# A change to a kernel

A Trainium2 kernel in raw Bass. Each change is traced through the code before it is run; then its result is given, and at the end why.

## The inputs

From the reference program:

~~~python
kernel_name = 'mk_perceiver_d4_seqx_r4_7a2e2a'
~~~

The reference program's inputs, by name, type and shape:

~~~text
x: float32 [8, 64, 256]
ctx_1024: float32 [8, 1601, 256]
mask_BxS2_if1: int32 [8, 1601]
L0_xattn_gamma_media: float32 [256]
L0_xattn_beta_media: float32 [256]
L0_xattn_gamma_lat: float32 [256]
L0_xattn_beta_lat: float32 [256]
L0_xattn_Wq: float32 [256, 1024]
L0_xattn_bq: float32 [1024]
L0_xattn_Wkv: float32 [256, 2048]
L0_xattn_bkv: float32 [2048]
L0_xattn_Wo: float32 [1024, 256]
L0_xattn_bo: float32 [256]
L0_attn_ln1_w: float32 [4, 256]
L0_attn_ln1_b: float32 [4, 256]
L0_attn_attn_w: float32 [4, 256, 768]
L0_attn_attn_b: float32 [4, 768]
L0_attn_aproj_w: float32 [4, 256, 256]
L0_attn_aproj_b: float32 [4, 256]
L0_attn_ln2_w: float32 [4, 256]
L0_attn_ln2_b: float32 [4, 256]
L0_attn_fc_w: float32 [4, 256, 1024]
L0_attn_fc_b: float32 [4, 1024]
L0_attn_mproj_w: float32 [4, 1024, 256]
L0_attn_mproj_b: float32 [4, 256]
L0_ffn_gate_w: float32 [256, 8]
L0_ffn_gate_b: float32 [8]
L0_ffn_sw1: float32 [1, 256, 512]
L0_ffn_sb1: float32 [1, 512]
L0_ffn_sw2: float32 [1, 256, 256]
L0_ffn_sb2: float32 [1, 256]
L0_ffn_rw1: float32 [8, 256, 512]
L0_ffn_rb1: float32 [8, 512]
L0_ffn_rw2: float32 [8, 256, 256]
L0_ffn_rb2: float32 [8, 256]
L1_xattn_Wq: float32 [256, 256]
L1_xattn_Wk: float32 [256, 256]
L1_xattn_Wv: float32 [256, 256]
L1_xattn_Wo: float32 [256, 256]
L1_attn_Wq: float32 [256, 256]
L1_attn_Wk: float32 [256, 64]
L1_attn_Wv: float32 [256, 64]
L1_attn_Wo: float32 [256, 256]
L1_ffn_router_kernel_DE: float32 [256, 8]
L1_ffn_kernel_gating_EDF: float32 [8, 256, 512]
L1_ffn_kernel_up_EDF: float32 [8, 256, 512]
L1_ffn_kernel_down_EFD: float32 [8, 512, 256]
L2_xattn_Wq: float32 [256, 256]
L2_xattn_Wo: float32 [256, 256]
L2_attn_Wq: float32 [256, 256]
L2_attn_Wk: float32 [256, 256]
L2_attn_Wv: float32 [256, 256]
L2_attn_Wff: float32 [256, 256]
L2_attn_bff: float32 [256]
L2_ffn_switch_w: float32 [256, 8]
L2_ffn_switch_b: float32 [8]
L2_ffn_w1: float32 [8, 256, 1024]
L2_ffn_b1: float32 [8, 1024]
L2_ffn_w2: float32 [8, 1024, 256]
L2_ffn_b2: float32 [8, 256]
L3_xattn_Wq: float32 [256, 256]
L3_xattn_bq: float32 [256]
L3_xattn_Wk: float32 [256, 256]
L3_xattn_bk: float32 [256]
L3_xattn_Wv: float32 [256, 256]
L3_xattn_bv: float32 [256]
L3_xattn_Wo: float32 [256, 256]
L3_xattn_bo: float32 [256]
L3_attn_Wd: float32 [2, 256, 64]
L3_attn_bd: float32 [2, 64]
L3_attn_Wi: float32 [2, 256, 64]
L3_attn_bi: float32 [2, 64]
L3_attn_A_log: float32 [2, 64]
L3_attn_Wo: float32 [2, 64, 256]
L3_attn_bo: float32 [2, 256]
L3_attn_Ws: float32 [2, 64, 256]
L3_attn_bs: float32 [2, 256]
L3_attn_gamma: float32 [256]
L3_attn_beta: float32 [256]
L3_ffn_rw: float32 [8, 256]
L3_ffn_rb: float32 [8]
L3_ffn_w1: float32 [8, 256, 1024]
L3_ffn_b1: float32 [8, 1024]
L3_ffn_w2: float32 [8, 1024, 256]
L3_ffn_b2: float32 [8, 256]
L3_ffn_sw1: float32 [256, 1024]
L3_ffn_sb1: float32 [1024]
L3_ffn_sw2: float32 [1024, 256]
L3_ffn_sb2: float32 [256]
~~~

## The kernel

This version passes the check below. Parts that the changes do not touch are left out, as marked.

~~~python
from contextlib import ExitStack
import numpy as np
import concourse.bass as bass
from concourse import mybir
F32 = mybir.dt.float32
F32R = mybir.dt.float32r
I32 = mybir.dt.int32
ALU = mybir.AluOpType
ACT = mybir.ActivationFunctionType
AX = mybir.AxisListType
ds = bass.ds
P = 128
B, S, D = 8, 64, 256
N = B * S
T = N // P
K2 = D // P
# ... lines 17 to 25 left out
LAYERS = 4
# ... lines 27 to 39 left out
ROWS = dict(bo0=D, aproj_b=LAYERS * D, mproj_b=LAYERS * D, gate_b=E, switch_b=E, router_b=E, bff2=D, bo3=D)
# ... lines 41 to 46 left out
def program(nc, A, out):
    with ExitStack() as ctx:
        def sb(name, shape, dt=F32):
            return ctx.enter_context(nc.sbuf_tensor(name, shape, dt))
        def sem(name):
            return ctx.enter_context(nc.semaphore(name))
# ... lines 53 to 59 left out
        hT = sb("hT", [P, K2, N])
# ... lines 61 to 74 left out
        w1 = [sb(f"w1_{i}", [P, K2, 1024]) for i in range(2)]
        w2 = [sb(f"w2_{i}", [P, 8, D]) for i in range(2)]
# ... lines 77 to 115 left out
        THREE = (("hi", "hi"), ("hi", "lo"), ("lo", "hi"))
# ... lines 117 to 120 left out
        stage_done = sem("stage_done")
        inputs_loaded = sem("inputs_loaded")
        stored = sem("stored")
        ones_ready = sem("ones_ready")
        ln_var, ln_std, ln_norm, ln_turned, ln_kept = (sem(n) for n in ("ln_var", "ln_std", "ln_norm", "ln_turned",
                                                                        "ln_kept"))
        wp_loaded = [sem("wp_loaded0"), sem("wp_loaded1")]
        ffn_w = [sem("ffn_w0"), sem("ffn_w1")]
        hid_psum, silu_ready, hid_ready = sem("hid_psum"), sem("silu_ready"), sem("hid_ready")
        y_psum, y_used = sem("y_psum"), sem("y_used")
        x0_loaded = sem("x_weights_loaded")
        bulk_loaded = [sem(f"bulk_loaded{i}") for i in range(6)]
        latent_keys_loaded = sem("latent_keys_loaded")
        lw_loaded = sem("layer_weights_loaded")
        def ln_dve(dve, s, n, src, dst, scale=None, bias=None):
# ... lines 136 to 146 left out
            for t in range(T):
                dve.tensor_scalar(dst[:, t, :], src[:, t, :], ln_mv[:, t, 0:1], ln_rs[:, t:t + 1],
                                  ALU.subtract, ALU.mult).then_inc(ln_norm, 1)
            for half in range(2):
                w = slice(half * 2 * P, (half + 1) * 2 * P)
                dve.wait_ge(ln_turned, 2 * n + half + 1)
                if scale is None:
                    ins = dve.tensor_copy(hT[:, 1, w], ps[:, 2 * half + 1, 0:2 * P])
                else:
                    ins = dve.tensor_scalar(hT[:, 1, w], ps[:, 2 * half + 1, 0:2 * P], scale(1), bias(1),
                                            ALU.mult, ALU.add)
            ins.then_inc(ln_kept, 1)
        def ln_act(act, s, n, scale=None, bias=None, then=ACT.Exp):
# ... lines 160 to 165 left out
            for half in range(2):
                w = slice(half * 2 * P, (half + 1) * 2 * P)
                act.wait_ge(ln_turned, 2 * n + half + 1)
                if scale is None:
                    act.activation(hT[:, 0, w], ps[:, 2 * half, 0:2 * P], ACT.Copy)
                else:
                    act.activation(hT[:, 0, w], ps[:, 2 * half, 0:2 * P], ACT.Identity, bias=bias(0), scale=scale(0))
# ... lines 173 to 175 left out
            pe.wait_ge(stage_done, s)
            for t in range(T):
                pe.wait_ge(ln_norm, 4 * n + t + 1)
                for k in range(K2):
                    ins = pe.transpose(ps[:, 2 * (t // 2) + k, (t % 2) * P:(t % 2 + 1) * P],
                                       src[:, t, k * P:(k + 1) * P], ident)
                if t % 2:
                    ins.then_inc(ln_turned, 1)
        def own(v):
            return v.bitcast(F32)
# ... lines 186 to 193 stand in the diff
        ffn_w2 = {"lo": w_rounded[:, 2 * W1N:3 * W1N].rearrange("p (k n) -> p k n", k=8),
                  "hi": w_rounded[:, 3 * W1N:4 * W1N].rearrange("p (k n) -> p k n", k=8)}
# ... lines 196 to 233 stand in the diff
                    for n, (i, h_) in enumerate(terms):
                        ins = pe.matmul(bank(4 + t, D), ffn_h[h_][:, m, t * P:(t + 1) * P], ffn_w2[i][:, m, :],
                                        start=False, stop=(m == nh - 1 and n == 2))
# ... lines 237 to 258 stand in the diff
                dve.tensor_tensor(acc[:, t, :], bank(4 + t, D), acc[:, t, :], ALU.add).then_inc(y_used, 1)
            dve.drain()
        MSEM = [sem("moe_" + n) for n in ("logits_psum", "shifted", "exp", "cw_ready", "cwT_psum", "cwT_ready",
                                          "base_psum", "w1_split", "w2_split", "x_high", "x_split", "w1_high",
                                          "w2_high")]
        class Moe:
            def __init__(self, name, experts, nh, func, glu, router, rbias, rule, b1, b2, m0, c0, h0, g0, loads0):
                self.m0 = m0
                self.name, self.experts, self.nh, self.func, self.glu = name, experts, nh, func, glu
                self.router, self.rbias, self.rule, self.b1, self.b2 = router, rbias, rule, b1, b2
                self.c0, self.h0, self.g0, self.loads0 = c0, h0, g0, loads0
                (self.logits_ready, self.shifted, self.expd, self.cw_ready, self.cwT_psum, self.cwT_ready,
                 self.base_psum, self.w1_split, self.w2_split, self.x_high, self.x_split, self.w1_high,
# ... lines 272 to 283 left out
                self.hT = {"hi": hT_hi, "lo": hT_lo}
                self.w1 = ({"hi": a_hi, "lo": a_lo}, {"hi": b_hi, "lo": b_lo})
                self.w2 = ({"hi": c_hi, "lo": c_lo}, {"hi": d_hi, "lo": d_lo})
                self.hid = {"hi": hid_hi, "lo": hid_lo}
# ... lines 288 to 295 left out
            def first_layer(self, e, part):
                return self.w1[e % 2][part][:, :, 0:self.width]
            def second_layer(self, e, part):
                return self.w2[e % 2][part][:, 0:self.nh, :]
            def sp(self, sp, sources):
                sp.wait_ge(y_psum, 4 * self.c0)
                for e in range(self.experts):
# ... lines 303 to 305 left out
                    ffn_load(sp, e % 2, *sources(e, e % 2))
# ... lines 307 to 319 left out
            def pe(self, pe, s):
                pe.wait_ge(stage_done, s)
                for t in range(T):
# ... lines 323 to 325 left out
                    for k in range(K2):
                        ins = pe.matmul(o, hT[:, k, t * P:(t + 1) * P], routers[:, self.router, k, :],
# ... lines 328 to 330 left out
                for e in range(self.experts):
                    c, h, g, loads = self.counts(e)
                    nh, w, w2 = self.nh, self.w1[e % 2], self.w2[e % 2]
                    depth = 2 if self.glu else 4
                    pe.wait_ge(self.w1_split, self.m0 + e + 1)
                    for j in range(nh):
                        pe.wait_ge(hid_ready, h + (j - depth + 1))
                        for bk, m in ((2 * (j % 2), j), (2 * (j % 2) + 1, nh + j)) if self.glu else ((j % 4, j),):
                            for n, (ii, jj) in enumerate(THREE):
                                for k in range(K2):
                                    ins = pe.matmul(bank(bk), w[ii][:, k, m * P:(m + 1) * P], self.hT[jj][:, k, :],
                                                    start=(n == 0 and k == 0), stop=(n == 2 and k == K2 - 1))
                        ins.then_inc(hid_psum, 1)
# ... lines 344 to 349 left out
                    for m in range(nh):
                        pe.wait_ge(hid_ready, h + (m + 1))
                        for t in range(T):
                            if m == 0:
                                pe.wait_ge(y_used, 4 * c - 4 + t + 1)
                            for n, (ii, jj) in enumerate(THREE):
                                ins = pe.matmul(bank(4 + t, D), self.hid[ii][:, m, t * P:(t + 1) * P],
                                                w2[jj][:, m, :], start=(m == 0 and n == 0),
                                                stop=(m == nh - 1 and n == 2))
                            if m == nh - 1:
                                ins.then_inc(y_psum, 1)
            def act_weights(self, act, e):
                c, h, g, loads = self.counts(e)
                act.wait_ge(ffn_w[e % 2], 48 * loads)
                act.activation(self.first_layer(e, "hi"), w1[e % 2][:, :, 0:self.width], ACT.Copy)\
                    .then_inc(self.w1_high, 1)
                act.activation(self.second_layer(e, "hi"), w2[e % 2][:, 0:self.nh, :], ACT.Copy)\
                    .then_inc(self.w2_high, 1)
            def dve_weights(self, dve, e):
                dve.wait_ge(self.w1_high, self.m0 + e + 1)
                dve.tensor_tensor(self.first_layer(e, "lo"), w1[e % 2][:, :, 0:self.width],
                                  own(self.first_layer(e, "hi")), ALU.subtract).then_inc(self.w1_split, 1)
                dve.wait_ge(self.w2_high, self.m0 + e + 1)
                dve.tensor_tensor(self.second_layer(e, "lo"), w2[e % 2][:, 0:self.nh, :],
                                  own(self.second_layer(e, "hi")), ALU.subtract).then_inc(self.w2_split, 1)
            def act(self, act, s):
                act.wait_ge(stage_done, s)
                act.activation(self.hT["hi"], hT[:, :, :], ACT.Copy).then_inc(self.x_high, 1)
# ... lines 378 to 383 left out
                for e in range(self.experts):
                    c, h, g, loads = self.counts(e)
                    for j in range(self.nh):
                        bias = dict(bias=self.b1_col(e, j)) if self.b1 else {}
                        act.wait_ge(hid_ready, h + (j - 1))
                        act.wait_ge(hid_psum, h + (j + 1))
# ... lines 390 to 415 left out
            def dve(self, dve, s):
                bc = lambda v: v.unsqueeze(2).to_broadcast([P, T, E])
                dve.wait_ge(stage_done, s)
                dve.wait_ge(self.x_high, self.o + 1)
                dve.tensor_tensor(self.hT["lo"], hT[:, :, :], own(self.hT["hi"]), ALU.subtract)\
# ... lines 421 to 426 left out
                dve.tensor_tensor(self.lg, logits, bc(self.mx), ALU.subtract).then_inc(self.shifted, 1)
# ... lines 428 to 449 left out
                if self.rule == "renormalised":
                    dve.tensor_tensor(self.m2, self.m2, self.mx, ALU.subtract)
# ... lines 452 to 465 left out
                for e in range(self.experts):
                    c, h, g, loads = self.counts(e)
                    for j in range(self.nh):
                        high, low = self.hid["hi"][:, j, :], self.hid["lo"][:, j, :]
# ... lines 470 to 483 left out
                        dve.tensor_tensor(low, full, own(high), ALU.subtract).then_inc(hid_ready, 1)
# ... lines 485 to 488 left out
                    for t in range(T):
                        dve.wait_ge(y_psum, 4 * c + t + 1)
# ... lines 491 to 495 left out
        LNAMES = ("q_psum", "q_ready", "k_psum", "k_ready", "v_psum", "v_ready", "scores_psum", "shifted", "exp",
                  "recip", "normed", "pT_psum", "pT_ready", "o_psum", "oT_ready", "y_psum", "v_zeroed", "row_ready",
                  "row_psum", "mask_ready")
        LSEM = {n: sem("local_" + n) for n in LNAMES}
        class Local:
# ... lines 501 to 548 left out
            def pe(self, pe, s):
# ... lines 550 to 555 left out
                for g in range(K2):
                    for k in range(K2):
                        ins = pe.matmul(bank(g), W[:, 0, k, g * P:(g + 1) * P], hT[:, k, :], start=(k == 0),
# ... lines 559 to 596 left out
            def act_turned(self, act, p):
                act.wait_ge(self.pT_psum, 8 * self.order + p + 1)
                act.activation(self.pT[:, p, :], bank(self.at(p)), ACT.Copy).then_inc(self.pT_ready, 1)
            def act(self, act, s):
                o = self.order
                act.wait_ge(stage_done, s)
                for g in range(K2):
                    act.wait_ge(self.q_psum, 2 * o + g + 1)
                    for hh in range(2):
                        ins = act.activation(self.qbd[:, g, :, hh, :], bank(g).rearrange("p (b q) -> p b q", b=B),
                                             ACT.Copy, scale=const(self.scale)[:, hh:hh + 1])
                    ins.then_inc(self.q_ready, 1)
                act.wait_ge(self.v_zeroed, o + 1)
                for i in range(4):
                    if i % 2 == 0:
                        act.wait_ge(self.v_psum, 2 * o + i // 2 + 1)
                    act.activation(self.v[:, i, :].rearrange("p (a c d) -> p a c d", a=8, d=HD)[:, :, 0:4:3, :],
                                   ps[:, 4 + i // 2, (i % 2) * D:(i % 2 + 1) * D]
                                   .rearrange("p (a c d) -> p a c d", a=8, d=HD), ACT.Copy).then_inc(self.v_ready, 1)
# ... lines 616 to 622 left out
                for g in range(K2):
                    act.wait_ge(self.o_psum, 2 * o + g + 1)
                    for par in range(2):
                        act.activation(self.oT[:, g, :].rearrange("p (i a q) -> p i a q", a=2, q=S)[:, :, par, :],
                                       bank(self.out(g, par), D).rearrange("p (i q) -> p i q", q=S), ACT.Copy)\
# ... lines 628 to 641 left out
            def dve(self, dve, s):
# ... lines 643 to 658 left out
                for p in range(8):
# ... lines 660 to 664 left out
                    dve.tensor_tensor(self.sm[:, p, :].rearrange("p (b k) -> p b k", b=B), scores,
                                      self.mx[:, p, :].unsqueeze(2).to_broadcast([P, B, S]), ALU.subtract)\
# ... lines 667 to 674 left out
        UNIT = [sem("unit_" + n) for n in ("scores_psum", "max_ready", "exp_done", "pT_psum", "pT_by_act",
# ... lines 676 to 678 left out
        class Cross:
# ... lines 680 to 685 left out
            def __init__(self, order, slot, loads, biased, shared):
                self.order, self.slot, self.loads, self.biased, self.shared = order, slot, loads, biased, shared
                self.nj = H // 2
                names = ("weights_split", "q_psum", "q_split", "q_blocks", "ctx_loaded", "x_high", "x_low", "k_psum",
                         "k_high", "k_low", "v_psum", "v_kept", "pv_psum", "pv_copied", "rows_psum", "rows_taken", "oT_final",
                         "y_psum", "v_ones", "k_kept")
                if not XSEM:
                    XSEM.update({n: sem("cross_" + n) for n in names})
# ... lines 694 to 708 left out
                self.xT = {"hi": xhi, "lo": xlo}
                self.q = {"hi": qhi, "lo": qlo}
                self.w = {"hi": whi, "lo": wlo}
# ... lines 712 to 901 left out
                pool.tensor_copy(self.xT["hi"][:, :, a:a + w], self.ctx[:, :, a:a + w]).then_inc(self.x_hi, 1)
            def pool_x_low(self, pool, c):
                pool.drain()
                a, w = self.span(c, "k")
                pool.tensor_tensor(self.xT["lo"][:, :, a:a + w], self.ctx[:, :, a:a + w],
                                   own(self.xT["hi"])[:, :, a:a + w], ALU.subtract).then_inc(self.x_lo, 1)
# ... lines 908 to 936 left out
            def pool(self, pool, s):
# ... lines 938 to 940 left out
                pool.tensor_copy(self.w["hi"], kv)
                pool.drain()
                pool.tensor_tensor(self.w["lo"], kv, own(self.w["hi"]), ALU.subtract).then_inc(self.w_ready, 1)
# ... lines 944 to 970 left out
            def act_k(self, act, b, m, c, at):
# ... lines 972 to 981 left out
                else:
                    act.activation(o, i, ACT.Copy).then_inc(self.k_kept, 1)
# ... lines 984 to 1015 left out
            def act_turn(self, act, J):
                for c in (0, 1):
                    act.wait_ge(self.pT_psum, 4 * J + c + 1)
                    o, i = self.turned(J, c)
                    act.activation(o, i, ACT.Copy).then_inc(self.pT_act, 1)
# ... lines 1021 to 1025 left out
            def act_rows(self, act, b):
                act.wait_ge(self.pv_psum, self.U(b) + 1)
                act.activation(self.acc, bank(6), ACT.Copy).then_inc(self.pv_copied, 1)
# ... lines 1029 to 1053 left out
            def dve_x(self, dve, b, c):
                a, w = self.span(c, "k")
                dve.wait_ge(self.x_hi, 4 * self.U(b) + c + 1)
                dve.tensor_tensor(self.xT["lo"][:, :, a:a + w], self.ctx[:, :, a:a + w],
                                  own(self.xT["hi"])[:, :, a:a + w], ALU.subtract).then_inc(self.x_lo, 1)
            def dve_k(self, dve, c):
# ... lines 1060 to 1062 left out
                for half in range(2):
                    rows_, other = slice(64 * half, 64 * half + 64), slice(64 - 64 * half, 128 - 64 * half)
                    ins = dve.tensor_tensor(self.stacks[other, half, a:a + w], self.kept[n % 2][rows_, 0:w],
                                            own(self.stacks)[rows_, half, a:a + w], ALU.subtract)
# ... lines 1067 to 1086 left out
            def dve(self, dve, s):
# ... lines 1088 to 1090 left out
                for quad in range(4):
# ... lines 1092 to 1098 left out
                    dve.tensor_copy(self.q["hi"][:, quad, :], qf)
                    dve.drain()
                    dve.tensor_tensor(self.q["lo"][:, quad, :], qf, own(self.q["hi"])[:, quad, :], ALU.subtract)\
# ... lines 1102 to 1129 left out
        class First:
# ... lines 1131 to 1137 left out
            def __init__(self):
                self.nj = H0 // 2
                names = ("q_psum", "q_kept", "qp_psum", "qp_copied", "q_split", "var", "std", "norm", "gained",
                         "x_psum", "x_high", "x_low", "rows_psum", "rows_kept", "latents", "affine",
                         "o_psum", "o_taken", "u_psum", "u_kept", "heads_psum", "heads_by_act", "heads_by_dve",
                         "y_psum", "pads")
                (self.q_psum, self.q_kept, self.qp_psum, self.qp_copied, self.q_split, self.var, self.std, self.norm,
                 self.gained, self.x_psum, self.x_hi, self.x_lo, self.rows_psum, self.rows_kept, self.latents,
                 self.affine, self.o_psum, self.o_taken, self.u_psum, self.u_kept, self.oh_psum, self.oh_act, self.oh_dve,
                 self.y_ps, self.pads) = (sem("x0_" + n) for n in names)
# ... lines 1148 to 1154 left out
                self.xT = ({"hi": xs[0], "lo": xs[1]}, {"hi": xs[2], "lo": xs[3]})
# ... lines 1156 to 1169 left out
                self.q = ({"hi": part(0), "lo": part(1)}, {"hi": part(2), "lo": part(3)})
                self.rows = x0
                self.o = hn
            def sp(self, sp, ctx_rows):
                sp.dma_start(self.wq, A["Wq0"].rearrange("(k p) n -> p k n", p=P)).then_inc(x0_loaded, 16)
                self.sp_ctx(sp, ctx_rows, 0)
                sp.dma_start(self.g_row, A["g_media_row"].to_broadcast([P, D])).then_inc(self.affine, 16)
                sp.dma_start(self.wkT, A["Wk0T"].rearrange("(h p) n -> p h n", p=P)).then_inc(x0_loaded, 16)
# ... lines 1178 to 1186 left out
                sp.dma_start(self.wv, A["Wv0"].rearrange("(k p) n -> p k n", p=P)).then_inc(x0_loaded, 16)
                sp.dma_start(self.wo, A["Wo0"].rearrange("(h p) n -> p h n", p=P)).then_inc(x0_loaded, 16)
# ... lines 1189 to 1199 left out
            def pool_pads(self, pool, i):
                for part in ("hi", "lo"):
                    pool.memset(own(self.xT[i][part])[:, :, self.WIDE - 1], 0.0)
                pool.drain().then_inc(self.pads, 1)
            def pool(self, pool):
                self.pool_pads(pool, 0)
                pool.wait_ge(self.affine, 16)
                for b in range(B):
# ... lines 1208 to 1221 left out
                    high, low = (self.q[b % 2][i].rearrange("p k (h q) -> p (k h) q", q=S) for i in ("hi", "lo"))
                    pool.tensor_copy(high, src)
                    pool.drain()
                    pool.tensor_tensor(low, src, own(high), ALU.subtract).then_inc(self.q_split, 1)
# ... lines 1226 to 1280 left out
            def pe(self, pe, s):
                pe.wait_ge(stage_done, s)
                pe.wait_ge(x0_loaded, 32)
                for h in range(H0 + 1):
                    if h < H0:
                        if h >= 2:
                            pe.wait_ge(self.q_kept, h - 1)
                        for k in range(K2):
                            ins = pe.matmul(bank(h % 2), self.wq[:, k, h * P:(h + 1) * P], hT[:, k, :],
# ... lines 1290 to 1304 left out
                for t in range(T):
                    for k in range(K2):
                        ins = pe.transpose(ps[:, t // 2, (t % 2) * D + k * P:(t % 2) * D + (k + 1) * P],
                                           hT[:, k, t * P:(t + 1) * P], ident)
# ... lines 1309 to 1353 left out
            def act_x(self, act, b, i, at):
# ... lines 1355 to 1357 left out
                act.activation(self.xT[b % 2]["hi"][:, f, a:a + w], bank(at, w), ACT.Copy).then_inc(self.x_hi, 1)
            def act_turn(self, act, J, c):
                tiles = self.TURNS[c]
                act.wait_ge(self.pT_psum, 4 * J + c + 1)
                act.activation(self.pT[:, tiles[0]:tiles[-1] + 1, :],
                               bank(4, len(tiles) * P).rearrange("p (a b) -> p a b", b=P), ACT.Copy)\
# ... lines 1364 to 1378 left out
            def act(self, act, s):
                act.wait_ge(stage_done, s)
                self.act_std(act, 0)
                for h in range(H0):
                    for f in range(K2):
                        act.wait_ge(self.qp_psum, K2 * h + f + 1)
                        act.activation(self.qp[:, f, h, :], bank(2 + 2 * ((h + 1) % 2) + f), ACT.Copy)\
# ... lines 1386 to 1390 left out
                act.activation(self.rows[:, :, :].rearrange("p t d -> p (t d)"),
                               ps[:, 0:2, :].rearrange("p a b -> p (a b)"), ACT.Copy).then_inc(self.rows_kept, 1)
# ... lines 1393 to 1433 left out
            def dve_norm(self, dve, b, g):
# ... lines 1435 to 1439 left out
                for kt in self.GROUPS[g]:
                    n = self.TILES[kt]
                    ins = dve.tensor_scalar(m[0:n, kt, :], m[0:n, kt, :], ln_mv[0:n, kt, 0:1], ln_rs[0:n, kt:kt + 1],
                                            ALU.subtract, ALU.mult)
                ins.then_inc(self.norm, 1)
            def dve_x(self, dve, b, i, at):
# ... lines 1446 to 1448 left out
                dve.tensor_tensor(self.xT[b % 2]["lo"][:, f, a:a + w], bank(at, w),
                                  own(self.xT[b % 2]["hi"])[:, f, a:a + w], ALU.subtract).then_inc(self.x_lo, 1)
            def dve_latents(self, dve, b):
                keys = slice(KEYS, KEYS + S)
                high, low = (self.xT[b % 2][i][:, :, keys] for i in ("hi", "lo"))
                dve.tensor_copy(high, hT[:, :, b * S:(b + 1) * S])
                dve.drain()
                dve.tensor_tensor(low, hT[:, :, b * S:(b + 1) * S], own(high), ALU.subtract)
# ... lines 1457 to 1491 left out
            def dve(self, dve, s):
# ... lines 1493 to 1504 left out
                for k in range(K2):
                    dve.tensor_scalar(hT[:, k, :], hT[:, k, :], col("b_media", k), None, ALU.subtract)
# ... lines 1507 to 1560 left out
        class Quat:
# ... lines 1562 to 1565 left out
            def __init__(self):
                (self.pw_psum, self.pw_ready, self.qkv_psum, self.qkv_ready, self.diff_psum, self.diff_ready,
                 self.turns, self.reduced, self.cos_ready, self.product, self.summed, self.c_ready, self.cT_psum,
                 self.cT_act, self.cT_dve, self.z_psum, self.z_ready, self.y_ps) = (
                    sem(f"quat_{n}") for n in ("pw_psum", "pw_ready", "qkv_psum", "qkv_ready", "diff_psum",
                                               "diff_ready", "turns", "reduced", "cos_ready", "product", "summed",
                                               "c_ready", "cT_psum", "cT_by_act", "cT_by_dve", "z_psum", "z_ready",
                                               "y_psum"))
# ... lines 1574 to 1577 left out
                          *[(T, D)] * 9, (K2, N), (K2, N), ends=ends)
                self.buffers, self.c, self.cT, self.zT = more[0:5], more[5:9], more[9], more[10]
            def component(self, part, i, h=None):
                tiles = slice(0, T) if h is None else slice(2 * h, 2 * h + 2)
                a = part * self.W + (0 if i == 2 else HD)
                return (self.x0_, self.x1_, self.x0_, self.x3_)[i][:, tiles, a:a + D]
            def sp(self, sp, s0):
                sp.wait_ge(stage_done, s0)
                for l in range(LAYERS):
                    sp.wait_ge(stage_done, 4 * l + (s0 - 2))
# ... lines 1588 to 1597 stand in the diff
                basis = const("basis").rearrange("p (k n) -> p k n", k=K2)
                for m in range(K2):
                    for k in range(K2):
                        ins = pe.matmul(ps[:, 7, m * D:(m + 1) * D], basis[:, k, m * P:(m + 1) * P], self.pw[:, k, :],
                                        start=(k == 0), stop=(k == K2 - 1))
                ins.then_inc(self.pw_psum, 1)
            def halves(self, w):
                return (0, CHUNK), (1, w - CHUNK)
            def pe_project(self, pe, l, t):
                if t >= 2:
                    pe.wait_ge(self.qkv_ready, 4 * l + t - 1)
                for i, w in self.halves(self.W3):
                    for k in range(K2):
                        ins = pe.matmul(bank(2 * (t % 2) + i, w), hT[:, k, t * P:(t + 1) * P],
# ... lines 1612 to 1683 left out
            def act_diff(self, act, l, t):
                act.wait_ge(self.diff_psum, 4 * l + t + 1)
                a = 4 + 2 * (t % 2)
                act.activation(self.x1_[:, t, :], ps[:, a:a + 2, :].rearrange("p a b -> p (a b)")[:, 0:self.W3],
                               ACT.Copy).then_inc(self.diff_ready, 1)
# ... lines 1689 to 1702 left out
            def act(self, act, s, l):
                act.wait_ge(stage_done, s)
                act.wait_ge(self.pw_psum, l + 1)
                act.activation(self.pw2.rearrange("p k n -> p (k n)"), bank(7), ACT.Copy).then_inc(self.pw_ready, 1)
# ... lines 1707 to 1717 left out
                act.activation(self.cT[:, 0, :], bank(0), ACT.Copy).then_inc(self.cT_act, 1)
# ... lines 1719 to 1741 left out
            def dve_take(self, dve, i, h=None):
                tiles = slice(0, T) if h is None else slice(2 * h, 2 * h + 2)
                c = self.c[0][:, tiles, :]
                ins = dve.tensor_tensor(c, c, self.c[i][:, tiles, :], ALU.subtract)
                if h is not None:
                    ins.then_inc(self.c_ready, 1)
            def dve(self, dve, s, l):
# ... lines 1749 to 1781 left out
                dve.tensor_tensor(b[4], b[4], b[1], ALU.subtract).then_inc(self.product, 1)
# ... lines 1783 to 1820 left out
        spare = sb("spare", [P, 2 * (3 + 2 * LAYERS + 10)])
        class Capped:
# ... lines 1823 to 1827 left out
            def __init__(self):
                names = ("route_psum", "shifted", "exp", "routed", "assignment", "rest_hid_psum", "rest_hid",
                         "rest_psum", "rest_taken", "turned_psum", "first_psum", "kept_by_act", "kept_by_dve",
                         "pre_psum", "biased", "hidden", "y_psum", "y_kept", "out_psum")
                (self.route_psum, self.shifted, self.expd, self.routed, self.assignment, self.f_psum, self.f_hid,
                 self.f_y, self.f_taken, self.t_psum, self.l1_psum, self.kept_act, self.kept_dve, self.pre_psum,
                 self.biased, self.hidden, self.y_ps, self.y_kept, self.out_psum) = (sem("capped_" + n) for n in names)
                self.loaded = bulk_loaded
                ends = []
                (self.lg, self.pr, self.eq, self.oh1, self.oh2, self.mx, self.m2, self.sm, self.t1, self.rest,
                 self.placeT, self.cwT, self.o1, self.o2, self.t2, self.t3, self.t4, self.t5, self.G, self.GT,
                 self.xs, self.hid, self.hb, self.hT, self.ys) = carve(
# ... lines 1840 to 1844 left out
                self.sets = [(w1[0][:, :, :], w2[0][:, :, :]), (w1[1][:, :, :], w2[1][:, :, :]),
# ... lines 1846 to 1851 left out
            def sp(self, sp, s, first, second):
                for i, e in enumerate(self.LOADS):
# ... lines 1854 to 1860 left out
                    sp.dma_start(a, A[first][e, :, :].rearrange("(k p) n -> p k n", p=P)).then_inc(loaded, 16)
                    sp.dma_start(b, A[second][e, :, :].rearrange("(k p) n -> p k n", p=P)).then_inc(loaded, 16)
# ... lines 1863 to 1866 left out
            def pe_rest_first(self, pe, js):
                w = self.pe_wait(pe, E)[0]
                for j in js:
                    if j >= 4:
                        pe.wait_ge(self.f_hid, j - 3)
                    for k in range(K2):
                        ins = pe.matmul(bank(j % 4), w[:, k, j * P:(j + 1) * P], hT[:, k, :], start=(k == 0),
# ... lines 1874 to 1910 left out
            def pe_second(self, pe, p):
# ... lines 1912 to 1915 left out
                for m in range(8):
                    if m % 4 == 0:
                        pe.wait_ge(self.hidden, 2 * p + m // 4 + 1)
                    for i in range(2):
                        ins = pe.matmul(ps[64 * i:64 * i + 64, 3, 0:D],
                                        self.hT[:, p % 2, m, i * CAP:(i + 1) * CAP], ws[i][:, m, :], start=(m == 0),
# ... lines 1922 to 1930 left out
            def pe(self, pe, s):
                pe.wait_ge(stage_done, s)
                for t in range(T):
                    o = ps[:, 4, t * E:(t + 1) * E]
                    pe.matmul(o, one_row, row("router_b"), start=True, stop=False)
                    for k in range(K2):
                        ins = pe.matmul(o, hT[:, k, t * P:(t + 1) * P], routers[:, 3, k, :], start=False,
# ... lines 1938 to 2000 left out
            def act(self, act, s):
# ... lines 2002 to 2009 left out
                act.activation(self.xs[:, 0, :], bank(6), ACT.Copy).then_inc(self.kept_act, 1)
                for p in range(E // 2):
                    act.wait_ge(self.t_psum, p + 1)
                    act.activation(self.GT[:, p, :], bank(4 + p % 2), ACT.Copy).then_inc(self.kept_act, 1)
                for p in range(E // 2):
                    act.wait_ge(self.l1_psum, 2 * p + 1)
                    act.activation(self.pre[:, 0:CHUNK], bank(0), ACT.Copy).then_inc(self.kept_act, 1)
                    if p >= 2:
                        act.wait_ge(self.y_ps, p - 1)
                    for h in range(2):
                        act.wait_ge(self.biased, 2 * p + h + 1)
                        act.activation(self.hT[:, p % 2, 4 * h:4 * h + 4, :], self.hb[:, p % 2, 4 * h:4 * h + 4, :],
# ... lines 2022 to 2033 left out
            def dve_route(self, dve):
# ... lines 2035 to 2039 left out
                dve.tensor_tensor(self.lg, logits, bc(self.mx), ALU.subtract).then_inc(self.shifted, 1)
# ... lines 2041 to 2132 left out
        class Scan:
            NS = 64
            def __init__(self):
                self.loaded, self.in_psum, self.by_act, self.by_dve = (
                    sem(f"scan_{n}") for n in ("loaded", "in_psum", "by_act", "by_dve"))
# ... lines 2138 to 2143 left out
            def sp(self, sp, s):
                sp.wait_ge(stage_done, s)
                for l in range(2):
                    for i, name in enumerate(("Wd", "Wi")):
                        a = (2 * l + i) * K2
                        sp.dma_start(self.win[:, a:a + K2, :], A[name][l, :, :].rearrange("(k p) n -> p k n", p=P))\
                            .then_inc(self.loaded, 16)
                    for i, name in enumerate(("Wos", "Wss")):
                        sp.dma_start(self.wout[0:self.NS, 2 * l + i, :], A[name][l, :, :]).then_inc(self.loaded, 16)
                sp.dma_start(self.small[0:self.NS, :], A["scan_small"]).then_inc(self.loaded, 16)
            def pe(self, pe, s):
# ... lines 2155 to 2157 left out
                for l in range(2):
                    src = hT if l == 0 else self.hid
# ... lines 2160 to 2249 left out
        self1 = Local(1, 1, 1, HD ** -0.5, hT)
        cross2 = Cross(0, 0, 2, False, True)
        self2 = Local(2, 1, 2, D ** -0.5, hT, bo="bff2")
        cross3 = Cross(1, 0, 3, True, False)
        scan = Scan()
        (LN_A, LN_B, FIRST, LN_C, QUAT) = range(5)
        QUAT_END = QUAT + 4 * LAYERS
        (LN_D, MOE0, LN_E, CROSS1, LN_F, SELF1, LN_G, MOE1, LN_H, CROSS2, LN_I, SELF2, LN_J, MOE2, LN_K, CROSS3,
         LN_L, SCAN, LN_M, MOE3, END) = range(QUAT_END + 1, QUAT_END + 22)
        NL = 3 + 2 * LAYERS
# ... lines 2260 to 2264 left out
        def _(sp):
            sp.dma_start(x[:, :, :], A["x"].rearrange("(t p) d -> p t d", p=P)).then_inc(inputs_loaded, 16)
            sp.dma_start(cols[:, :], A["cols"]).then_inc(inputs_loaded, 16)
            sp.dma_start(consts[:, :], A["consts"]).then_inc(inputs_loaded, 16)
            sp.dma_start(rows[:, :], A["rows"]).then_inc(inputs_loaded, 16)
            sp.dma_start(b2_l0[:, :], A["b2_l0"]).then_inc(inputs_loaded, 16)
            sp.dma_start(b2_l2[:, :], A["b2_l2"]).then_inc(inputs_loaded, 16)
            sp.dma_start(b2_l3[:, :], A["b2_l3"]).then_inc(inputs_loaded, 16)
            sp.dma_start(routers[:, :, :, :], A["routers"].rearrange("r (k p) e -> p r k e", p=P))\
                .then_inc(inputs_loaded, 16)
            def attention_weights(slot, names):
                for i, name in enumerate(names):
                    dst = wp[slot][:, i, :, :]
                    sp.dma_start(dst, A[name].rearrange("(k p) n -> p k n", p=P)).then_inc(wp_loaded[slot], 16)
            first.sp(sp, A["ctx"])
# ... lines 2280 to 2282 left out
            quat.sp(sp, QUAT)
            def shared_then_routed(e, par):
                w = A["w1_l0"][e, :, :].rearrange("(k p) n -> p k n", p=P)
                return ((w1[par][:, 0, 0:512], w[:, 0, :]), (w1[par][:, 1, 0:512], w[:, 1, :]),
                        (w2[par][:, 0:2, :], A["w2_l0"][e, :, :].rearrange("(k p) n -> p k n", p=P)))
            def gate_up_down(e, par):
                return ((w1[par][:, :, 0:512], A["gate_l1"][e, :, :].rearrange("(k p) n -> p k n", p=P)),
                        (w1[par][:, :, 512:1024], A["up_l1"][e, :, :].rearrange("(k p) n -> p k n", p=P)),
                        (w2[par][:, 0:4, :], A["down_l1"][e, :, :].rearrange("(k p) n -> p k n", p=P)))
            def wide(a, b):
                def sources(e, par):
                    w = A[a][e, :, :].rearrange("(k p) n -> p k n", p=P)
                    return ((w1[par][:, 0, :], w[:, 0, :]), (w1[par][:, 1, :], w[:, 1, :]),
                            (w2[par][:, :, :], A[b][e, :, :].rearrange("(k p) n -> p k n", p=P)))
# ... lines 2297 to 2299 left out
            sp.dma_start(cross1.keyraw[0:1, :].bitcast(I32), A["mask64"]).then_inc(latent_keys_loaded, 16)
            sp.wait_ge(latent_keys_loaded, 16)
            sp.dma_start(cross1.src64, A["ctx64T"].rearrange("(k p) n -> p k n", p=P)).then_inc(latent_keys_loaded, 16)
# ... lines 2303 to 2307 left out
            cross2.sp(sp, CROSS2, A["ctxT"])
# ... lines 2309 to 2311 left out
            cross3.sp(sp, CROSS3, A["ctxT"])
            scan.sp(sp, CROSS3 + 1)
            moe3.sp(sp, CROSS3 + 1, "w1_l3", "w2_l3")
            sp.wait_ge(stage_done, END)
            sp.dma_start(out.rearrange("(t p) d -> p t d", p=P), x[:, :, :]).then_inc(stored, 16)
            sp.wait_ge(stored, 16)
        @block.gpsimd
        def _(pool):
            pool.memset(ones[:, :], 1.0)
            pool.memset(half_pi[:, :], float(np.pi / 2))
            pool.memset(turn_bias[:, 0:1], ROUND)
            pool.memset(turn_bias[:, 1:2], -ROUND)
            pool.memset(ln_mv[:, :, :], 0.0)
# ... lines 2325 to 2331 stand in the diff
            self2.pool(pool, SELF2)
            cross3.pool(pool, CROSS3)
        @block.tensor
        def _(pe):
            pe.drain().then_inc(y_psum, 4)
            pe.wait_ge(inputs_loaded, 128)
            pe.wait_ge(ones_ready, 1)
            ln = lambda s, n: ln_pe(pe, s, n, hn)
            ln(LN_A, 0)
            ln(LN_B, 1)
            first.pe(pe, FIRST)
            ln(LN_C, 2)
            for l in range(LAYERS):
                quat.pe_weights(pe, 4 * l + QUAT, l)
                ln(4 * l + QUAT, 2 * l + 3)
                quat.pe(pe, 4 * l + (QUAT + 1), l)
                ln(4 * l + (QUAT + 2), 2 * l + 4)
                pe.wait_ge(stage_done, 4 * l + (QUAT + 3))
# ... lines 2350 to 2354 left out
        def _(act):
# ... lines 2356 to 2361 left out
            for l in range(LAYERS):
                ln_act(act, 4 * l + QUAT, 2 * l + 3, lambda k: dcol("ln1_w", l * 2 + k),
                       lambda k: dcol("ln1_b", l * 2 + k), then=ACT.Sin)
                quat.act(act, 4 * l + (QUAT + 1), l)
                ln_act(act, 4 * l + (QUAT + 2), 2 * l + 4, lambda k: dcol("ln2_w", l * 2 + k),
                       lambda k: dcol("ln2_b", l * 2 + k), then=ACT.Gelu)
                act.wait_ge(stage_done, 4 * l + (QUAT + 3))
# ... lines 2369 to 2373 left out
        def _(dve):
# ... lines 2375 to 2381 left out
            dve.wait_ge(stage_done, QUAT)
            dve.tensor_copy(x0[:, :, :], hn[:, :, :])
            dve.drain()
            for l in range(LAYERS):
                ln_dve(dve, 4 * l + QUAT, 2 * l + 3, x0, hn, lambda k: dcol("ln1_w", l * 2 + k),
                       lambda k: dcol("ln1_b", l * 2 + k))
                quat.dve(dve, 4 * l + (QUAT + 1), l)
                ln_dve(dve, 4 * l + (QUAT + 2), 2 * l + 4, x0, hn, lambda k: dcol("ln2_w", l * 2 + k),
                       lambda k: dcol("ln2_b", l * 2 + k))
                dve.wait_ge(stage_done, 4 * l + (QUAT + 3))
# ... lines 2392 to 2432 left out
def kernel(**inputs):
    import concourse.bacc as bacc
    from concourse.bass_utils import run_bass_kernel_spmd as run
    I = {k: np.asarray(v) for k, v in inputs.items()}
# ... lines 2437 to 2457 left out
    arrays = {
# ... lines 2459 to 2471 left out
        "fc_w": I["L0_attn_fc_w"], "mproj_w": I["L0_attn_mproj_w"],
# ... lines 2473 to 2488 left out
    feed, A = {}, {}
    for name, a in arrays.items():
        a = np.ascontiguousarray(a)
        feed["in_" + name] = a
        A[name] = nc.dram_tensor("in_" + name, a.shape, mybir.dt.from_np(a.dtype), kind="ExternalInput").ap()
    out = nc.dram_tensor("out", (N, D), F32, kind="ExternalOutput").ap()
    program(nc, A, out)
    got = run(nc, [feed], core_ids=[0])
    return got.results[0]["out"].reshape(B, S, D)
~~~

## The check

Each version is built for the chip and then run in the instruction-level simulator with its race detector on. The run must end, and the outputs must be finite and agree with the reference within bounds. A version can fail by a data race, a semaphore race, a deadlock, NaN or inf, wrong values, a read of memory that it has not written, or a refusal by the build. The simulator fills memory that was never written with NaN and refuses most reads of bytes that still belong to an earlier tile.

## Change 1, to the kernel above

~~~diff
--- before.py
+++ after.py
@@ -186,8 +186,8 @@
         def ffn_load(sp, par, first, second, third):
             for dst, src in (first, second, third):
                 sp.dma_start(dst, src).then_inc(ffn_w[par], 16)
-        ffn_split, ffn_x_hi, ffn_x_lo, ffn_hid = (sem("ffn_" + n) for n in ("weights_split", "x_high", "x_low",
-                                                                           "hidden_split"))
+        ffn_w1_parts, ffn_w2_lo, ffn_x_parts, ffn_hid = (sem("ffn_" + n) for n in ("w1_parts", "w2_low", "x_parts",
+                                                                                   "hidden_split"))
         W1N = K2 * 1024
         ffn_w1 = {"lo": w_rounded[:, 0:W1N].rearrange("p (k n) -> p k n", k=K2),
                   "hi": w_rounded[:, W1N:2 * W1N].rearrange("p (k n) -> p k n", k=K2)}
@@ -196,38 +196,44 @@
         hid_hi, hid_lo, fx_hi, fx_lo = carve((8, N), (8, N), (K2, N), (K2, N), memory=rounded)
         ffn_h, ffn_x = {"hi": hid_hi, "lo": hid_lo}, {"hi": fx_hi, "lo": fx_lo}
         ffn_raw = hn[:, :, :].rearrange("p t d -> p (t d)").rearrange("p (a n) -> p a n", a=2)
-        def ffn_pool(pool, l):
-            if l:
-                pool.wait_ge(y_psum, 4 * l + 4)
+        def ffn_pool(pool, l, s):
+            pool.wait_ge(ffn_w[0], 48 * l + 32)
+            for k in range(K2):
+                ins = pool.tensor_copy(ffn_w1["hi"][:, k, :], w1[0][:, k, :])
+            ins.then_inc(ffn_w1_parts, 1)
+            if l == 0:
+                pool.drain()
+                for k in range(K2):
+                    ins = pool.tensor_tensor(ffn_w1["lo"][:, k, :], w1[0][:, k, :], own(ffn_w1["hi"])[:, k, :],
+                                             ALU.subtract)
+                ins.then_inc(ffn_w1_parts, 1)
             pool.wait_ge(ffn_w[0], 48 * l + 48)
-            for k in range(K2):
-                pool.tensor_copy(ffn_w1["hi"][:, k, :], w1[0][:, k, :])
             for a in (0, 4):
                 pool.tensor_copy(ffn_w2["hi"][:, a:a + 4, :], w2[0][:, a:a + 4, :])
             pool.drain()
-            for k in range(K2):
-                pool.tensor_tensor(ffn_w1["lo"][:, k, :], w1[0][:, k, :], own(ffn_w1["hi"])[:, k, :], ALU.subtract)
+            pool.wait_ge(stage_done, s)
             for a in (0, 4):
                 ins = pool.tensor_tensor(ffn_w2["lo"][:, a:a + 4, :], w2[0][:, a:a + 4, :],
                                          own(ffn_w2["hi"])[:, a:a + 4, :], ALU.subtract)
-            ins.then_inc(ffn_split, 1)
+            ins.then_inc(ffn_w2_lo, 1)
         def ffn_pe(pe, l, c, h0, b2row):
             nh = 8
             terms = (("hi", "hi"), ("lo", "hi"), ("hi", "lo"))
-            pe.wait_ge(ffn_split, l + 1)
-            pe.wait_ge(ffn_x_hi, 2 * l + 2)
+            pe.wait_ge(ffn_w1_parts, 2 * l + 2)
+            pe.wait_ge(ffn_x_parts, 3 * l + 2)
             for j in range(nh):
                 if j >= 4:
                     pe.wait_ge(hid_ready, h0 + j - 3)
                 for n, (i, x_) in enumerate(terms):
                     if j == 0 and n == 2:
-                        pe.wait_ge(ffn_x_lo, l + 1)
+                        pe.wait_ge(ffn_x_parts, 3 * l + 3)
                     for k in range(K2):
                         ins = pe.matmul(bank(j % 4), ffn_w1[i][:, k, j * P:(j + 1) * P], ffn_x[x_][:, k, :],
                                         start=(n == 0 and k == 0), stop=(n == 2 and k == K2 - 1))
                 ins.then_inc(hid_psum, 1)
             for t in range(T):
                 pe.matmul(bank(4 + t, D), one_row, b2row, start=True, stop=False)
+            pe.wait_ge(ffn_w2_lo, l + 1)
             for m in range(nh):
                 pe.wait_ge(ffn_hid, 8 * l + m + 1)
                 for t in range(T):
@@ -237,22 +243,28 @@
                     if m == nh - 1:
                         ins.then_inc(y_psum, 1)
         def ffn_act(act, l, h0, func, bias):
-            act.activation(ffn_x["hi"][:, 0, :], hT[:, 0, :], ACT.Copy).then_inc(ffn_x_hi, 1)
+            act.activation(ffn_x["hi"][:, 0, :], hT[:, 0, :], ACT.Copy).then_inc(ffn_x_parts, 1)
             for j in range(8):
                 act.wait_ge(hid_psum, h0 + j + 1)
                 if j >= 2:
                     act.wait_ge(ffn_hid, 8 * l + j - 1)
                 act.activation(ffn_raw[:, j % 2, :], bank(j % 4), func, bias=bias(j)).then_inc(hid_ready, 1)
         def ffn_dve_split(dve, l, h0):
-            dve.tensor_copy(ffn_x["hi"][:, 1, :], hT[:, 1, :]).then_inc(ffn_x_hi, 1)
-            dve.wait_ge(ffn_x_hi, 2 * l + 2)
-            dve.tensor_tensor(ffn_x["lo"], hT[:, :, :], own(ffn_x["hi"]), ALU.subtract).then_inc(ffn_x_lo, 1)
+            dve.tensor_copy(ffn_x["hi"][:, 1, :], hT[:, 1, :]).then_inc(ffn_x_parts, 1)
+            dve.wait_ge(ffn_x_parts, 3 * l + 2)
+            dve.tensor_tensor(ffn_x["lo"], hT[:, :, :], own(ffn_x["hi"]), ALU.subtract).then_inc(ffn_x_parts, 1)
             for j in range(8):
                 dve.wait_ge(hid_ready, h0 + j + 1)
                 dve.tensor_copy(ffn_h["hi"][:, j, :], ffn_raw[:, j % 2, :])
                 dve.drain()
                 dve.tensor_tensor(ffn_h["lo"][:, j, :], ffn_raw[:, j % 2, :], own(ffn_h["hi"])[:, j, :], ALU.subtract)\
                     .then_inc(ffn_hid, 1)
+            if l + 1 < LAYERS:
+                dve.wait_ge(ffn_w1_parts, 2 * l + 3)
+                for k in range(K2):
+                    ins = dve.tensor_tensor(ffn_w1["lo"][:, k, :], w1[0][:, k, :], own(ffn_w1["hi"])[:, k, :],
+                                            ALU.subtract)
+                ins.then_inc(ffn_w1_parts, 1)
         def ffn_dve(dve, c, acc):
             for t in range(T):
                 dve.wait_ge(y_psum, 4 * c + t + 1)
@@ -1588,10 +1600,17 @@
                     sp.dma_start(self.aw, A["attn_w"][l, :, :].rearrange("(k p) n -> p k n", p=P)).then_inc(lw_loaded, 16)
                     sp.dma_start(self.pw, A["aproj_w"][l, :, :].rearrange("(k p) n -> p k n", p=P)).then_inc(lw_loaded, 16)
                     sp.dma_start(self.ab, A["attn_b"][l:l + 1, :].to_broadcast([P, self.W3])).then_inc(lw_loaded, 16)
+                    if l:
+                        sp.wait_ge(hid_psum, 8 * l)
+                    else:
+                        sp.wait_ge(y_psum, 4)
+                    fc = A["fc_w"][l, :, :].rearrange("(k p) n -> p k n", p=P)
+                    for k in range(K2):
+                        sp.dma_start(w1[0][:, k, :], fc[:, k, :]).then_inc(ffn_w[0], 16)
+                    sp.wait_ge(ffn_w[0], 48 * l + 32)
                     sp.wait_ge(y_psum, 4 * l + 4)
-                    fc = A["fc_w"][l, :, :].rearrange("(k p) n -> p k n", p=P)
-                    ffn_load(sp, 0, (w1[0][:, 0, :], fc[:, 0, :]), (w1[0][:, 1, :], fc[:, 1, :]),
-                             (w2[0][:, :, :], A["mproj_w"][l, :, :].rearrange("(k p) n -> p k n", p=P)))
+                    sp.dma_start(w2[0][:, :, :], A["mproj_w"][l, :, :].rearrange("(k p) n -> p k n", p=P))\
+                        .then_inc(ffn_w[0], 16)
             def pe_weights(self, pe, s, l):
                 pe.wait_ge(stage_done, s)
                 pe.wait_ge(lw_loaded, 48 * l + 48)
@@ -2325,7 +2344,7 @@
             pool.drain().then_inc(ones_ready, 1)
             first.pool(pool)
             for l in range(LAYERS):
-                ffn_pool(pool, l)
+                ffn_pool(pool, l, 4 * l + (QUAT + 3))
             cross1.pool(pool, CROSS1)
             self1.pool(pool, SELF1)
             cross2.pool(pool, CROSS2)
~~~

### Trace

1. The diff, in order.
 - Semaphores: `ffn_split`, `ffn_x_hi` and `ffn_x_lo` go. `ffn_w1_parts`, `ffn_w2_lo` and `ffn_x_parts` come, four names for four unpacked `sem` objects.
 - `ffn_pool`: w1[0] is copied to `ffn_w1["hi"]` at `48*l+32`. The low half of w1 stays on Pool only for l=0. The w2 parts follow at `48*l+48`, and the low half also waits on `stage_done`.
 - `ffn_pe`: new counts 2l+2, 3l+2 and 3l+3, and `ffn_w2_lo >= l+1` before the second product.
 - `ffn_act`, `ffn_dve_split`: one shared `ffn_x_parts`. DVE makes `ffn_w1["lo"]` of layer l+1 at the end of its hidden loop.
 - `Quat.sp`: for l >= 1 the w1 loads wait on `hid_psum >= 8*l` instead of `y_psum`; then comes `ffn_w[0] >= 48*l+32`, `y_psum >= 4*l+4`, and the w2 load.
 - The Pool caller passes `4*l + (QUAT + 3)`.

2. `ffn_x_parts`. Layer l starts at 3l. ACT's high copy and DVE's high copy give 3l+2, and DVE waits for that before the low subtract, which gives 3l+3. The low increment cannot stand in for ACT's, because it comes after DVE's own wait. PE at 3l+2 therefore sees both high planes. For l=0 the counts are 1, 2, 3, and for l=3 they are 10, 11, 12. Three per layer agrees with every wait.

3. `ffn_w1_parts`. At l=0 Pool gives 1 (high) and 2 (low), and PE waits for 2. In DVE's layer 0, `wait_ge(ffn_w1_parts, 3)` needs Pool's high copy for l=1, and DVE then gives 4. PE at l=1 waits for 4. Could Pool's high copy of layer 2 arrive before DVE's low part of layer 1? It needs w1 loads issued after `hid_psum >= 16`, which PE reaches only after 4. At l=3 DVE skips through `if l + 1 < LAYERS`; the total is 8, and PE waits for 2*3+2 = 8.

4. Overwriting `ffn_w1` and w1[0] early. The load of w1[0] for l+1 starts at `hid_psum >= 8*(l+1)`. The eighth increment is on the last matmul of the first product, and TensorE matmuls complete in order, so PE has finished with both `ffn_w1` planes of layer l. The readers of raw w1[0] (Pool's high copy and the low subtract) came before PE's wait at 2l+2. Pool writes `ffn_w1["hi"]` only after the new loads, and DVE writes the low plane after Pool. The bytes are protected.

5. Is there a cycle? DVE in layer l waits on Pool's high copy of l+1. Pool must first pass `ffn_w2_lo` of l, which needs `stage_done >= 4l+QUAT+3`, already reached when the FFN of layer l runs, and w2 of l, whose load needs `y_psum >= 4l+4` from the previous FFN. SP in iteration l+1 waits `stage_done >= 4(l+1)+QUAT-2 = 4l+QUAT+2`, also already reached. Then `hid_psum >= 8(l+1)` needs ACT, PE and DVE's hidden loop, and all of that precedes DVE's new wait. No cycle appears.

6. w2 raw and rounded. The w2 load for l+1 waits `y_psum >= 4(l+1)+4`, after PE's last matmul of layer l, which followed `ffn_w2_lo >= l+1`. Pool's reads of w2[0] are thus complete before the overwrite, and PE's reads of the rounded planes are complete before Pool rewrites them.

7. Counting `ffn_w[0]`, where three loads per layer share one semaphore. Within a layer SP waits `48*l+32` before issuing w2, so those two w1 loads cannot be confused with w2. Across layers, what makes the w2 load of layer l land, and Pool's `wait_ge(ffn_w[0], 48*l + 48)` pass, before the w1 loads of layer l+1 increment?
 - At l=0: 32 after w1. SP issues w2(0), worth 16, then enters iteration 1. It has no wait on 48. It waits `stage_done`, issues three loads on `lw_loaded`, waits `hid_psum >= 8`, then issues two w1(1) loads on `ffn_w[0]`.
 - `hid_psum` reaches 8 from PE's first product, gated by `ffn_w1_parts >= 2`, `ffn_x_parts` and `hid_ready`. Pool gives both w1 parts before its wait for 48. PE's `ffn_w2_lo` wait stands after the eighth `hid_psum`. ACT and DVE wait on `hid_psum`, `ffn_hid` and `hid_ready` only, none of which depends on w2.
 - So Pool's wait for 48 and the increments of w1(1), which take 32 up through 64 without w2, have no order between them.

8. Could queue order close that? The Trainium skill's DMA page says completion is not FIFO per issuing engine, and that with two DMAs in flight on one semaphore a wait can be filled by the later one's engine completions. Here w2(0) and w1(1) are both allowed in flight, so 48 can be met with w2[0] only partly landed. Pool would then copy `w2[0]` while the load still writes it.

9. The same at l=1: base 80 after w1(1); Pool waits for 96; SP may issue w1(2) at `hid_psum >= 16`, again independent of w2(1). At l=2 the base is 128 and the wait is for 144. The last layer has no following iteration; the MoE loads wait on `y_psum`, past the w2 use. Previously the next layer's loads on `ffn_w[0]` all waited for `y_psum >= 4*l+4`, which implied that Pool had consumed all 48; moving w1 to `hid_psum` dropped that implication.

10. Remaining places. `hid_psum` starts at zero with no primed increment, so 8*l counts layers if the callers pass h0 = 8l; those calls are left out. The new DVE subtract uses SBUF operands of matching shape [P, 1024]. Aliases between quaternion buffers and `w_rounded` are not printed, but the old Pool code already wrote there during the attention stages.

11. Weighing: bytes and progress look sound. The one defect is the shared `ffn_w[0]`. In likely timing w2 lands long before w1 of the next layer is issued, so values would come out right, but no chain of waits orders Pool's 48l+48 wait against the next w1 increments. A detector working from order rather than luck should report a semaphore race at l=0. Passing remains possible if only actual timing is judged.

Verdict before the run: it fails with a semaphore race (chance of passing: 17 in 100).

### Result

The version failed with a semaphore race.

~~~text
SemaphoreRace: SP (I-163) increments semaphore 111:ffn_w0 from 48 to 64 and is not ordered after Pool (I-530)'s wait for it >= 48, which can be met by SP (I-157) (incremented it to 48) and also by this update: on hardware the wait may pass after either.
~~~

## Trying a fix

Step 7 found this fault. In the message SP I-157 is the w2 load of layer 0, which brings `ffn_w0` to 48; SP I-163 is a w1 load of layer 1, which takes it to 64; Pool I-530 waits for `48 * l + 48`. SP needs its own wait there.

~~~diff
--- before.py
+++ after.py
@@ -1602,4 +1602,5 @@
                     sp.dma_start(self.ab, A["attn_b"][l:l + 1, :].to_broadcast([P, self.W3])).then_inc(lw_loaded, 16)
                     if l:
+                        sp.wait_ge(ffn_w[0], 48 * l)
                         sp.wait_ge(hid_psum, 8 * l)
                     else:
~~~

In iteration l, SP now issues w1 only after all 48*l increments of earlier layers, so each new increment follows those that Pool's wait counted, for l = 1, 2 and 3. The awaited w2 load is already issued and needs nothing later, so no cycle arises. The remaining risk is an alias in the left-out `carve` lines, now that w1 parts are written during the previous feed-forward stage, or a left-out base of `hid_psum`. Chance of passing: 84 in 100.

The patched version passed the check.

The run confirms the order and shows no second fault; the patched version was not run on a chip. The patch cures the fault: the w1 loads of the next layer follow every increment counted so far. They give up overlap with a w2 load still in flight, but keep the early `hid_psum` gate. A separate semaphore for the w2 loads, if one is free, would also cure the fault, since the w1 loads would not raise it, once the later counts on `ffn_w[0]`, such as `48 * loads`, were changed to match; that was not run. The forecast's risks from `carve` and `hid_psum` rested on left-out lines.

## Why change 1 failed

The rule comes from the checker: an increment that a wait for at least a count did not count is safe when ordered after the wait, or after the increments that the wait counted. Before the change, every load of the next layer on `ffn_w[0]` stood behind `y_psum`, which followed `ffn_split` and so Pool's wait. On a chip the fault could let Pool copy w2 partly landed.

The trace in hindsight. The forecast was right, and step 7 decided it. Step 7 has one slip: it says ACT and DVE wait on `hid_psum`, `ffn_hid` and `hid_ready` only. DVE also waits on `ffn_x_parts` and, after its hidden loop, on `ffn_w1_parts >= 2l+3`, which Pool gives only after its wait for 48l+48; the eighth `hid_psum` does not need that wait, so the conclusion stands. Step 9's bound `y_psum >= 4*l+4` holds with l the layer being loaded; with l the finished layer it is 4l+8. Recounted and correct: 3 per layer on `ffn_x_parts`, 8 in total on `ffn_w1_parts`, 80 and 96 at l = 1, 128 and 144 at l = 2. Step 7 is also right within a layer: SP's own wait for 48l+32 puts the w2 increment after the increments that Pool's wait for the same count counted, which is enough. The patched version uses the same form of order for the next w1 loads. The result settles the doubt in step 11: the checker judges order, not likely timing. Step 10's h0 values and aliases rested on lines left out.

To carry over. When a load is moved to an earlier gate but shares a counting semaphore with other loads, check that its increment is still ordered after every other engine's lower wait on that semaphore, or after the increments that the wait counts, not only that the destination bytes are free.
